# A change to a kernel

A Trainium2 kernel in Tile for eight cores. Each change is traced through the code before it is run; then its result is given, and at the end why.

## The inputs

From the reference program:

~~~python
kernel_name = 'mk_seq_postln_d1_jaxref_r4_ed1e14'
~~~

The reference program's inputs, by name, type and shape, before any split over the cores:

~~~text
L0_attn_x: bfloat16 [8, 512, 256]
L0_attn_Wqkv: bfloat16 [256, 768]
L0_attn_Wout: bfloat16 [256, 256]
L0_ffn_w1_w: bfloat16 [1024, 256]
L0_ffn_w1_s: bfloat16 [1024]
L0_ffn_w2_w: bfloat16 [1024, 256]
L0_ffn_w2_s: bfloat16 [1024]
L0_ffn_h1_w: bfloat16 [1024, 1024]
L0_ffn_h1_s: bfloat16 [1024]
L0_ffn_h2_w: bfloat16 [1024, 1024]
L0_ffn_h2_s: bfloat16 [1024]
L0_ffn_w3_w: bfloat16 [256, 1024]
L0_ffn_w3_s: bfloat16 [256]
~~~

## The kernel

This version passes the check below.

~~~python
import numpy as np
import ml_dtypes
from concourse import mybir, bass
from concourse.libnrt import PhysicalAddress, get_dma_mask_from_physical, logical_to_physical_core_id
BF = mybir.dt.bfloat16
F32 = mybir.dt.float32
ET = mybir.EngineType
AF = mybir.ActivationFunctionType
OP = mybir.AluOpType
def input_shard_spec():
    return {"L0_attn_x": (("core_a", "core_b", "hbm"), None, None)}
def _tables():
    r = np.arange(128) % 32
    d = r % 16
    theta = 1.0 / 10000.0 ** ((d % 8) / 8.0)
    ang = np.arange(512)[None, :] * theta[:, None]
    sign = np.where(d >= 8, -1.0, 1.0)[:, None]
    trig = np.where((r < 16)[:, None], np.cos(ang), sign * np.sin(ang))
    fold = np.zeros((128, 128))
    for g in range(4):
        for o in range(32):
            dd = o if o < 16 else (o - 16 + 8) % 16
            fold[32 * g + dd, 32 * g + o] = 1.0
            fold[32 * g + 16 + (dd + 8) % 16, 32 * g + o] = 1.0
    k, q = np.arange(128)[:, None], np.arange(128)[None, :]
    masks = np.concatenate([q >= k, q < k], axis=1).astype(np.float64)
    return np.concatenate([trig[:, 0:128], fold, np.eye(128), trig[:, 128:], masks], axis=1).astype(ml_dtypes.bfloat16)
def kernel(tc, ins, outs):
    nc = tc.nc
    out = outs[0]
    x = ins["L0_attn_x"]
    consts = nc.inline_tensor(_tables(), name="attn_tables")
    with (
        tc.sbuf_pool(name="w", bufs=1) as wp,
        tc.sbuf_pool(name="work", bufs=4) as sb,
        tc.psum_pool(name="ps_a", bufs=8) as ps_a,
    ):
        cst = wp.tile([128, 768], BF, name="cst")
        cmask = wp.tile([128, 256], BF, name="cmask")
        wq = wp.tile([128, 2, 256], BF, name="wq")
        wk = wp.tile([128, 2, 256], BF, name="wk")
        wv = wp.tile([128, 2, 256], BF, name="wv")
        wout = wp.tile([128, 2, 256], BF, name="wout")
        srow = wp.tile([32, 128], BF, name="srow")
        s3b = wp.tile([128, 256], BF, name="s3b")
        xT = [wp.tile([128, 2, 128], BF, name=f"xT{c}") for c in range(4)]
        w1T = wp.tile([128, 2, 1024], BF, name="w1T")
        w2T = wp.tile([128, 2, 1024], BF, name="w2T")
        h1T = [wp.tile([128, 8, 512], BF, name=f"h1T{i}") for i in range(2)]
        h2T = [wp.tile([128, 8, 512], BF, name=f"h2T{i}") for i in range(2)]
        w3T = wp.tile([128, 8, 256], BF, name="w3T")
        recv = wp.tile([128, 7, 4, 256], BF, name="recv")
        wq_v = ins["L0_attn_Wqkv"].rearrange("(k p) c -> p k c", p=128)
        nc.gpsimd.dma_start(out=wk[:], in_=wq_v[:, :, 256:512])
        nc.sync.dma_start_transpose(xT[0][:], x[0, 0:128])
        nc.scalar.dma_start(out=cst[:, 0:384], in_=consts[:, 0:384])
        nc.gpsimd.dma_start(out=wq[:], in_=wq_v[:, :, 0:256])
        nc.sync.dma_start_transpose(xT[1][:], x[0, 128:256])
        nc.scalar.dma_start(out=cst[:, 384:768], in_=consts[:, 384:768])
        nc.scalar.dma_start(out=wv[:], in_=wq_v[:, :, 512:768])
        nc.sync.dma_start_transpose(xT[2][:], x[0, 256:384])
        nc.sync.dma_start_transpose(xT[3][:], x[0, 384:512])
        nc.gpsimd.dma_start(out=cmask[:], in_=consts[:, 768:1024])
        nc.gpsimd.dma_start(out=wout[:], in_=ins["L0_attn_Wout"].rearrange("(k p) c -> p k c", p=128))
        for i, n in enumerate(("w1", "w2", "h1", "h2")):
            nc.gpsimd.dma_start(out=srow[8 * i : 8 * i + 8, :], in_=ins[f"L0_ffn_{n}_s"].rearrange("(o p) -> o p", p=128))
        nc.gpsimd.dma_start(out=s3b[:], in_=ins["L0_ffn_w3_s"].rearrange("(a c) -> a c", a=1).broadcast_to([128, 256]))
        nc.sync.dma_start_transpose(w1T[:], ins["L0_ffn_w1_w"][:])
        nc.sync.dma_start_transpose(w2T[:], ins["L0_ffn_w2_w"][:])
        for w, n in ((h1T, "h1"), (h2T, "h2")):
            for i in range(2):
                nc.sync.dma_start_transpose(w[i][:], ins[f"L0_ffn_{n}_w"][512 * i : 512 * i + 512, :])
        nc.sync.dma_start_transpose(w3T[:], ins["L0_ffn_w3_w"][:])
        fold, ident = cst[:, 128:256], cst[:, 256:384]
        trig = [cst[:, c : c + 128] for c in (0, 384, 512, 640)]
        zero = wp.tile([128, 512], BF, name="zero")
        nc.vector.memset(zero[:], 0.0)
        mhalf = wp.tile([128, 1], F32, name="mhalf")
        nc.vector.memset(mhalf[:], -0.5)
        eps = wp.tile([128, 1], F32, name="eps")
        nc.vector.memset(eps[:], 1e-5)
        ones = wp.tile([128, 1], BF, name="ones")
        nc.vector.memset(ones[:], 1.0)
        one = wp.tile([128, 1], F32, name="one")
        nc.vector.memset(one[:], 1.0)
        warm = wp.tile([128, 2], F32, name="warm")
        nc.scalar.activation(warm[:, 0:1], one[:], AF.Exp)
        nc.gpsimd.tensor_tensor(warm[:, 1:2], one[:], mhalf[:], OP.pow)
        def spin():
            p = ps_a.tile([128, 512], F32, name="pa")
            nc.tensor.matmul(p[:], zero[:, 0:128], zero[:], start=True, stop=True)
        def preload(i):
            nc.scalar.activation(warm[:, 0:1], one[:], (AF.Silu, AF.Gelu)[i])
        for i in range(6):
            spin()
        vone = [wp.tile([128, 16, 17], BF, name=f"vone{c}") for c in range(4)]
        for c in range(4):
            nc.vector.memset(vone[c][:, :, 16:17], 1.0)
        wdup = [[wp.tile([128, 16, 2, 16], BF, name=f"wdup{w}{k}") for k in range(2)] for w in range(2)]
        for which in (1, 0):
            for k in range(2):
                src = (wq, wk)[which][:, k].rearrange("p (h o d) -> p h o d", o=1, d=16).broadcast_to([128, 16, 2, 16])
                nc.vector.tensor_copy(wdup[which][k][:], src)
        qf, kf, kc, pend = {}, {}, {}, {}
        def halves(split):
            return (slice(0, 2), slice(2, 4)) if split else (slice(0, 4),)
        def project(which, c):
            ps = [ps_a.tile([128, 4, 128], F32, name="pa") for _ in halves(which and c == 0)]
            for t in range(4):
                p = ps[t * len(ps) // 4]
                for k in range(2):
                    nc.tensor.matmul(p[:, t], wdup[which][k][:, 4 * t : 4 * t + 4], xT[c][:, k], start=k == 0, stop=k == 1)
            pend["qk"[which], c] = ps
        def rotate(which, c):
            d = wp.tile([128, 4, 128], BF, name=f"{'qk'[which]}c{c}")
            ps = pend.pop(("qk"[which], c))
            for ts in halves(which and c == 0):
                p = ps[ts.start // 2] if len(ps) > 1 else ps[0]
                tr = trig[c].rearrange("p (o q) -> p o q", o=1).broadcast_to([128, ts.stop - ts.start, 128])
                nc.vector.tensor_tensor(d[:, ts], p[:, ts], tr, OP.mult)
            (qf, kc)[which][c] = d
        def fold_keys(c):
            ps = [ps_a.tile([128, 4, 128], F32, name="pa") for _ in halves(c == 0)]
            for p, ts in zip(ps, halves(c == 0)):
                nc.tensor.matmul(p[:, ts], fold, kc[c][:, ts], start=True, stop=True)
            pend["f", c] = ps
        def fold_copy(c, vec):
            d = wp.tile([128, 4, 128], BF, name=f"kf{c}")
            for p, ts in zip(pend.pop(("f", c)), halves(c == 0)):
                (nc.vector.tensor_copy if vec else nc.scalar.copy)(d[:, ts], p[:, ts])
            kf[c] = d
        def values(c):
            p = ps_a.tile([128, 16, 16], F32, name="pa")
            for k in range(2):
                nc.tensor.matmul(p[:], xT[c][:, k], wv[:, k], start=k == 0, stop=k == 1)
            pend["v", c] = p
        def values_copy(c):
            nc.vector.tensor_copy(vone[c][:, :, 0:16], pend.pop(("v", c))[:])
        x1 = [wp.tile([128, 256], BF, name=f"x1_{c}") for c in range(4)]
        x1T = [wp.tile([128, 2, 256], BF, name=f"x1T{c}") for c in range(2)]
        pts = {}
        def scores(qb, kb):
            s = [ps_a.tile([128, 4, 128], F32, name="pa") for j in range(4)]
            for t in range(4):
                for j in range(4):
                    r = slice(32 * j, 32 * j + 32)
                    nc.tensor.matmul(s[j][:, t], kf[kb][r, t], qf[qb][r, t], start=True, stop=True)
            pend["s", qb, kb] = s
        def exps(qb, kb, jp):
            s = pend["s", qb, kb]
            pt = sb.tile([128, 2, 4, 128], BF, name="pt", bufs=14)
            for jj in range(2):
                nc.scalar.activation(pt[:, jj], s[2 * jp + jj][:], AF.Exp, scale=0.25)
            pts[(qb, kb, jp)] = pt
        def mask(qb, kb, jp, vec):
            ptv = pts[(qb, kb, jp)][:].rearrange("p a b q -> p (a b) q")
            if vec:
                m = cmask[:, 0:128] if qb == kb else cmask[:, 128:256]
                mb = m.rearrange("p (o q) -> p o q", o=1).broadcast_to([128, 8, 128])
                nc.vector.tensor_tensor(ptv, ptv, mb, OP.mult)
            elif qb == kb:
                nc.gpsimd.affine_select(ptv, ptv, [[0, 8], [1, 128]], OP.is_ge, 0.0, base=0, channel_multiplier=-1)
            else:
                nc.gpsimd.affine_select(ptv, ptv, [[0, 8], [-1, 128]], OP.is_gt, 0.0, base=0, channel_multiplier=1)
        def stats(h, root):
            st = sb.tile([128, 6], F32, name="lnst")
            nc.vector.bn_stats(st[:], h)
            mv = sb.tile([128, 2], F32, name="lnmv")
            nc.vector.bn_aggr(mv[:], st[:])
            sd = sb.tile([128, 1], F32, name="lnsd")
            if not root:
                nc.vector.tensor_scalar(sd[:], mv[:, 1:2], 1e-5, None, OP.add)
            return h, mv, sd
        def invert(s, root):
            h, mv, sd = s
            rs = sb.tile([128, 1], F32, name="lnrs")
            if root:
                nc.scalar.activation(sd[:], mv[:, 1:2], AF.Sqrt, bias=eps[:])
                nc.vector.reciprocal(rs[:], sd[:])
            else:
                nc.gpsimd.tensor_tensor(rs[:], sd[:], mhalf[:], OP.pow)
            return h, mv, rs
        def standardize(s, dst):
            h, mv, rs = s
            nc.vector.tensor_scalar(dst, h, mv[:, 0:1], rs[:], OP.subtract, OP.mult)
        po, ots, lns = {}, {}, {}
        rden = wp.tile([128, 4, 16, 1], F32, name="rden")
        okay = wp.tile([128, 64], BF, name="okay")
        flag = wp.tile([1, 1], mybir.dt.int32, name="flag")
        def in_range():
            rf = rden[:].rearrange("p a h o -> p (a h o)")
            c = sb.tile([128, 64], F32, name="clamped")
            nc.vector.tensor_scalar(c[:], rf, 1e-30, 1e25, OP.max, OP.min)
            nc.vector.tensor_tensor(okay[:], c[:], rf, OP.is_equal)
        def count():
            p = ps_a.tile([1, 64], F32, name="pa")
            nc.tensor.matmul(p[:], ones[:], okay[:], start=True, stop=True)
            pend["n"] = p
        def total():
            f = sb.tile([1, 1], F32, name="count")
            nc.vector.tensor_reduce(f[:], pend.pop("n")[:], mybir.AxisListType.X, OP.add)
            nc.vector.tensor_copy(flag[:], f[:])
        def exact(qb):
            o = ps_a.tile([128, 16, 17], F32, name="pa")
            kbs = [kb for kb in (qb - 1, qb) if kb >= 0]
            n = len(kbs)
            for h in range(16):
                t, r = h // 4, slice(32 * (h % 4), 32 * (h % 4) + 32)
                s = ps_a.tile([128, n, 128], F32, name="pa")
                for i, kb in enumerate(kbs):
                    nc.tensor.matmul(s[:, i], qf[qb][r, t], kf[kb][r, t], start=True, stop=True)
                sm = sb.tile([128, n, 128], F32, name="sm", bufs=2)
                nc.scalar.copy(sm[:], s[:])
                for i, kb in enumerate(kbs):
                    if kb == qb:
                        nc.gpsimd.affine_select(sm[:, i], sm[:, i], [[-1, 128]], OP.is_ge, -3e38, base=0, channel_multiplier=1)
                    else:
                        nc.gpsimd.affine_select(sm[:, i], sm[:, i], [[1, 128]], OP.is_gt, -3e38, base=0, channel_multiplier=-1)
                m = sb.tile([128, 1], F32, name="rowmax", bufs=2)
                nc.vector.tensor_reduce(m[:], sm[:].rearrange("p a k -> p (a k)"), mybir.AxisListType.X, OP.max)
                nm = sb.tile([128, 1], F32, name="negmax", bufs=2)
                nc.vector.tensor_scalar(nm[:], m[:], -0.25, None, OP.mult)
                e = sb.tile([128, n, 128], BF, name="pn", bufs=2)
                nc.scalar.activation(e[:], sm[:], AF.Exp, bias=nm[:], scale=0.25)
                tp = ps_a.tile([128, n, 128], BF, name="pa")
                for i in range(n):
                    nc.tensor.transpose(tp[:, i], e[:, i], ident)
                pe_t = sb.tile([128, n, 128], BF, name="pnt", bufs=2)
                nc.vector.tensor_copy(pe_t[:], tp[:])
                for i, kb in enumerate(kbs):
                    nc.tensor.matmul(o[:, h], pe_t[:, i], vone[kb][:, h], start=i == 0, stop=i == n - 1)
            pend["o", qb] = o
        def weigh(qb):
            o = ps_a.tile([128, 16, 17], F32, name="pa")
            kbs = [kb for kb in (qb - 1, qb) if kb >= 0]
            for h in range(16):
                t, j = h // 4, h % 4
                for i, kb in enumerate(kbs):
                    nc.tensor.matmul(o[:, h], pts[(qb, kb, j // 2)][:, j % 2, t], vone[kb][:, h], start=i == 0, stop=i == len(kbs) - 1)
            pend["o", qb] = o
        def normalize(qb):
            o = pend.pop(("o", qb))
            rd = rden[:, qb]
            nc.vector.reciprocal(rd, o[:, :, 16:17])
            on = sb.tile([128, 16, 16], BF, name="on")
            nc.vector.tensor_tensor(on[:], o[:, :, 0:16], rd.broadcast_to([128, 16, 16]), OP.mult)
            po[qb] = on
        def flip(qb):
            ot_p = ps_a.tile([128, 2, 128], BF, name="pa")
            onf = po[qb][:].rearrange("p h d -> p (h d)")
            for k in range(2):
                nc.tensor.transpose(ot_p[:, k], onf[:, 128 * k : 128 * k + 128], ident)
            pend["t", qb] = ot_p
        def flip_copy(qb):
            ot = sb.tile([128, 2, 128], BF, name="ot")
            nc.vector.tensor_copy(ot[:], pend.pop(("t", qb))[:])
            ots[qb] = ot
        def outproj(qb):
            pr = ps_a.tile([128, 256], F32, name="pa")
            for i in range(2):
                nc.tensor.matmul(pr[:, 128 * i : 128 * i + 128], xT[qb][:, i], ident, start=True, stop=False)
                for k in range(2):
                    nc.tensor.matmul(pr[:, 128 * i : 128 * i + 128], ots[qb][:, k], wout[:, k, 128 * i : 128 * i + 128], start=False, stop=k == 1)
            pend["p", qb] = pr
        def stats1(qb):
            lns[qb] = stats(pend.pop(("p", qb))[:], False)
        def invert1(qb):
            lns[qb] = invert(lns[qb], False)
        def norm1(qb):
            standardize(lns.pop(qb), x1[qb][:])
        def flip_x1(qb):
            xp = ps_a.tile([128, 2, 128], BF, name="pa")
            for k in range(2):
                nc.tensor.transpose(xp[:, k], x1[qb][:, 128 * k : 128 * k + 128], ident)
            pend["x", qb] = xp
        def flip_x1_copy(qb):
            nc.vector.tensor_copy(x1T[qb // 2][:, :, 128 * (qb % 2) : 128 * (qb % 2) + 128], pend.pop(("x", qb))[:])
        g0 = wp.tile([128, 8, 512], BF, name="g0")
        g1 = wp.tile([128, 8, 512], BF, name="g1")
        g2 = wp.tile([128, 8, 512], BF, name="g2")
        w3s = wp.tile([128, 8, 256], BF, name="w3s")
        y = [wp.tile([128, 256], BF, name=f"y{i}") for i in range(4)]
        sc = wp.tile([128, 32], F32, name="sc")
        s1h = wp.tile([128, 8], F32, name="s1h")
        s12 = wp.tile([128, 8], F32, name="s12")
        def scales():
            pst = ps_a.tile([128, 32], BF, name="pa")
            nc.tensor.transpose(pst[:], srow[:], ident[0:32, 0:32])
            pend["c"] = pst
        def scales_copy():
            nc.vector.tensor_copy(sc[:], pend.pop("c")[:])
            nc.vector.tensor_scalar(s1h[:], sc[:, 0:8], 0.5, None, OP.mult)
            nc.vector.tensor_tensor(s12[:], s1h[:], sc[:, 8:16], OP.mult)
        def gated(hf, o):
            oc = slice(128 * o, 128 * o + 128)
            p = ps_a.tile([128, 2, 256], F32, name="pa")
            for i, w in enumerate((w1T, w2T)):
                for k in range(2):
                    nc.tensor.matmul(p[:, i], w[:, k, oc], x1T[hf][:, k], start=k == 0, stop=k == 1)
            pend["g", hf, o] = p
        def activate(hf, o):
            a = sb.tile([128, 256], F32, name="ga", bufs=8)
            fn, s = (AF.Tanh, s1h) if hf else (AF.Silu, sc)
            nc.scalar.activation(a[:], pend["g", hf, o][:, 0], fn, scale=s[:, o : o + 1])
            pend["a", hf, o] = a
        def product(hf, o):
            u = sb.tile([128, 256], F32, name="gu", bufs=8)
            nc.vector.scalar_tensor_tensor(u[:], pend["a", hf, o][:], 1.0, pend["g", hf, o][:, 0], OP.add, OP.mult)
            pend["a", hf, o] = u
        def gate(hf, o):
            a, s = pend.pop(("a", hf, o)), s12[:, o : o + 1] if hf else sc[:, 8 + o : 9 + o]
            nc.vector.scalar_tensor_tensor(g0[:, o, 256 * hf : 256 * hf + 256], pend.pop(("g", hf, o))[:, 1], s, a[:], OP.mult, OP.mult)
        def hidden(tk, o, w, src, p=None):
            oc = slice(128 * (o % 4), 128 * (o % 4) + 128)
            if p is None:
                p = ps_a.tile([128, tk.stop - tk.start], F32, name="pa")
            for k in range(8):
                nc.tensor.matmul(p[:], w[o // 4][:, k, oc], src[:, k, tk], start=k == 0, stop=k == 7)
            pend["h", tk.start, o] = p
        def gelu(tk, o, dst, sofs):
            nc.scalar.activation(dst[:, o, tk], pend.pop(("h", tk.start, o))[:], AF.Gelu, scale=sc[:, sofs + o : sofs + o + 1])
        def layer(tk, os, w, src, dst, sofs):
            for o in os:
                hidden(tk, o, w, src)
                gelu(tk, o, dst, sofs)
        lo, hi, both = slice(0, 256), slice(256, 512), slice(0, 512)
        def final(qb):
            hf, c = qb // 2, 128 * (qb % 2)
            p = ps_a.tile([128, 256], F32, name="pa")
            for i in range(2):
                nc.tensor.matmul(p[:, 128 * i : 128 * i + 128], x1T[hf][:, i, c : c + 128], ident, start=True, stop=False)
                for k in range(8):
                    nc.tensor.matmul(p[:, 128 * i : 128 * i + 128], g2[:, k, 128 * qb : 128 * qb + 128], w3s[:, k, 128 * i : 128 * i + 128], start=False, stop=k == 7)
            pend["y", qb] = p
        def stats2(qb, root):
            lns[qb] = stats(pend.pop(("y", qb))[:], root)
        def invert2(qb, root):
            lns[qb] = invert(lns[qb], root)
        def norm2(qb):
            standardize(lns.pop(qb), y[qb][:])
        steps = {
            "K": (lambda c: project(1, c), lambda c: []),
            "Q": (lambda c: project(0, c), lambda c: []),
            "k": (lambda c: rotate(1, c), lambda c: [f"K{c}"]),
            "q": (lambda c: rotate(0, c), lambda c: [f"Q{c}"]),
            "F": (fold_keys, lambda c: [f"k{c}"]),
            "f": (lambda c: fold_copy(c, c > 0), lambda c: [f"F{c}"]),
            "V": (values, lambda c: []),
            "v": (values_copy, lambda c: [f"V{c}"]),
            "S": (scores, lambda q, k: [f"f{k}", f"q{q}"]),
            "E": (exps, lambda q, k, j: [f"S{q}{k}"]),
            "D": (lambda q, k, j: mask(q, k, j, True), lambda q, k, j: [f"E{q}{k}{j}"]),
            "P": (lambda q, k, j: mask(q, k, j, False), lambda q, k, j: [f"E{q}{k}{j}"]),
            "W": (weigh, lambda q: [f"m{q}{k}{j}" for k in (q - 1, q) if k >= 0 for j in (0, 1)] + [f"v{k}" for k in (q - 1, q) if k >= 0]),
            "w": (normalize, lambda q: [f"W{q}"]),
            "T": (flip, lambda q: [f"w{q}"]),
            "t": (flip_copy, lambda q: [f"T{q}"]),
            "O": (outproj, lambda q: [f"t{q}"]),
            "o": (stats1, lambda q: [f"O{q}"]),
            "r": (invert1, lambda q: [f"o{q}"]),
            "A": (norm1, lambda q: [f"r{q}"]),
            "X": (flip_x1, lambda q: [f"A{q}"]),
            "x": (flip_x1_copy, lambda q: [f"X{q}"]),
            "B": (lambda _: in_range(), lambda _: [f"w{c}" for c in range(4)]),
            "N": (lambda _: count(), lambda _: ["B0"]),
            "n": (lambda _: total(), lambda _: ["N0"]),
            "Y": (preload, lambda i: []),
            "Z": (spin, lambda: []),
            "C": (lambda _: scales(), lambda _: []),
            "c": (lambda _: scales_copy(), lambda _: ["C0"]),
            "G": (gated, lambda h, o: [f"x{2 * h}", f"x{2 * h + 1}"]),
            "s": (activate, lambda h, o: [f"G{h}{o}", "c0"]),
            "u": (product, lambda h, o: [f"s{h}{o}"]),
            "h": (gate, lambda h, o: [f"u{h}{o}" if h else f"s{h}{o}"]),
            "H": (lambda h, o: hidden((lo, hi)[h], o, h1T, g0), lambda h, o: [f"h{h}{k}" for k in range(8)]),
            "L": (lambda h, o: gelu((lo, hi)[h], o, g1, 16), lambda h, o: [f"H{h}{o}"]),
        }
        pe = "K0 Q0 F0 K1 S00 Q1 F1 V0 K2 Q2 S11 V1 F2 S10 W0 K3 Q3 S22 T0 F3 V2 O0 S21 W1 C0 Z Z T1 V3 S33 X0 O1 Z S32 Z W2 Z Z X1 Z T2 G00 O2 G01 W3 G02 G03 X2 G04 T3 G05 G06 N0 G07 O3 Z H00 H01 H02 X3 H03 G10 G11 H04 G12 G13 H05 G14 G15 H06 G16 G17 H07"
        act = "f0 E000 E001 E110 E111 E100 E101 E220 E221 E210 E211 E330 E331 E320 E321 Y0 s00 s01 s02 s03 s04 s05 s06 s07 Y1 L00 L01 L02 L03 s10 s11 L04 s12 s13 L05 s14 s15 L06 s16 s17 L07"
        dve = "k0 q0 k1 q1 f1 v0 D000 k2 q2 v1 f2 w0 k3 q3 t0 f3 v2 o0 w1 A0 c0 t1 x0 D211 o1 v3 D331 A1 w2 x1 t2 o2 h00 h01 w3 A2 h02 x2 h03 t3 B0 h04 h05 h06 n0 h07 o3 A3 x3 u10 u11 h10 u12 h11 u13 h12 u14 h13 u15 h14 u16 h15 u17 h16 h17"
        pool = "P001 P110 P111 P100 P101 P220 r0 P221 P210 P330 r1 P320 P321 r2 r3"
        lists, done = [q.split() for q in (pe, act, dve, pool)], set()
        with tc.manual_schedule(engines={ET.PE, ET.Activation, ET.DVE, ET.Pool}):
            while any(lists):
                moved = False
                for q in lists:
                    while q:
                        fn, need = steps[q[0][0]]
                        a = [int(i) for i in q[0][1:]]
                        if not all(n in done for n in need(*a)):
                            break
                        fn(*a)
                        done.add("m" + q[0][1:] if q[0][0] in "DP" else q[0])
                        q.pop(0)
                        moved = True
                assert moved, lists
            nc.gpsimd.tensor_tensor(w3s[:], w3T[:], s3b[:].rearrange("p (o c) -> p o c", o=1).broadcast_to([128, 8, 256]), OP.mult)
            layer(hi, range(8), h1T, g0, g1, 16)
            layer(both, range(2), h2T, g1, g2, 24)
            for o in (2, 3):
                hidden(both, o, h2T, g1)
            open_o = {o: pend["h", 0, o] for o in (2, 3)}
            good = nc.values_load(flag[:], engines=[ET.PE, ET.Activation, ET.DVE, ET.Pool])
            with tc.If(good != 8192, preferred_fallthrough_block=True):
                for c in range(4):
                    exact(c)
                    for fn in (normalize, flip, flip_copy, outproj, stats1, invert1, norm1, flip_x1, flip_x1_copy):
                        fn(c)
                for hf in range(2):
                    for o in range(8):
                        gated(hf, o)
                        activate(hf, o)
                        if hf:
                            product(hf, o)
                        gate(hf, o)
                layer(both, range(8), h1T, g0, g1, 16)
                layer(both, range(2), h2T, g1, g2, 24)
                for o in (2, 3):
                    hidden(both, o, h2T, g1, open_o[o])
            for o in (2, 3):
                gelu(both, o, g2, 24)
            nc.gpsimd.tensor_copy(recv[:, 0, 0, 0:1], g2[:, 3, 0:1])
            layer(lo, range(4, 8), h2T, g1, g2, 24)
            for qb in (0, 1):
                final(qb)
                stats2(qb, False)
                invert2(qb, False)
                norm2(qb)
            layer(hi, range(4, 8), h2T, g1, g2, 24)
            nc.scalar.activation(warm[:, 0:1], one[:], AF.Sqrt)
            final(2)
            stats2(2, True)
            invert2(2, True)
            shift = sb.tile([128, 1], F32, name="shift")
            nc.vector.scalar_tensor_tensor(shift[:], lns[2][1][:, 0:1], -1.0, lns[2][2][:], OP.mult, OP.mult)
            final(3)
            stats2(3, True)
            h, mv, rs = lns.pop(2)
            nc.scalar.activation(y[2][:], h, AF.Identity, bias=shift[:], scale=rs[:])
            invert2(3, True)
            norm2(3)
        o_v = out[:, :, :].rearrange("b (t p) c -> b p t c", p=128)
        with tc.collective(replica_groups=[list(range(8))], shared_outs=[recv[:]], sems=4) as cc:
            for arm in tc.SwitchCoreId([ET.Pool, ET.SP]):
                rank = arm.logical % 8
                if rank == 0:
                    cc.wait_entry_barrier(synchronizes=[recv[:]])
                    total = 0
                    for r in range(1, 8):
                        ph = logical_to_physical_core_id(arm.logical + r, arm.node_id_4, trn_type="TRN2")
                        total += get_dma_mask_from_physical(ph, arm.pa.phys).bit_count()
                    for t in range(4):
                        nc.sync.dma_start(out=o_v[0][:, t], in_=y[t][:])
                        cc.wait_inc(cc.sems[t], total, acquire=[recv[:, :, t]])
                        nc.sync.dma_start(out=o_v[1:8, :, t].rearrange("b p c -> p b c"), in_=recv[:, :, t])
                else:
                    dst = logical_to_physical_core_id(arm.logical - rank, arm.node_id_4, trn_type="TRN2")
                    pa = PhysicalAddress.from_phys(dst)
                    mask_e = get_dma_mask_from_physical(arm.pa.phys, dst)
                    for t in range(4):
                        cc.remote_dma(
                            recv[:, rank - 1, t], y[t][:], remote_sem=cc.sems[t],
                            pid=pa.pnc, routing_id=pa.rid, dma_engine_mask=mask_e,
                        )
~~~

## The check

Each version is built for the chip and then run in the instruction-level simulator with its race detector on. The run must end, and the outputs must be finite and agree with the reference within bounds. A version can fail by a data race, a semaphore race, a deadlock, NaN or inf, wrong values, a read of memory that it has not written, or a refusal by the build. The simulator fills memory that was never written with NaN and refuses most reads of bytes that still belong to an earlier tile. Tile gives a tile its slot at its first write; tiles of one tag take their slots in the order in which the code first writes them, while other ready work may be reordered; a deadlock over slots is found when the kernel is built. The race detector takes semaphore waits and drains, with what follows from them, as order. Queue order serves between TensorE's matmuls and transposes, except in the row-tile case below; on another engine it does not order a compute instruction's write after an earlier compute instruction's read, whatever the distance. It also counts as data races, when nothing orders them, two engines on one PSUM bank and 32-partition quadrant, reads included; two matmuls from different row tiles of one tiling mode into one bank and quadrant; and two Pool instructions in which different Q7 cores both read or both write the same 16 partitions, the cores being counted from each operand's start partition. A wait on an engine's compute instruction covers its earlier compute instructions. Most reads of SBUF or PSUM bytes last written under another tensor's name are refused, padding included.

## Change 1, to the kernel above

~~~diff
--- before.py
+++ after.py
@@ -23,7 +23,7 @@
             fold[32 * g + dd, 32 * g + o] = 1.0
             fold[32 * g + 16 + (dd + 8) % 16, 32 * g + o] = 1.0
     k, q = np.arange(128)[:, None], np.arange(128)[None, :]
-    masks = np.concatenate([q >= k, q < k], axis=1).astype(np.float64)
+    masks = np.concatenate([q >= k, q < k, np.where(q < k, 0.0, -1e30), np.where(q >= k, 0.0, -1e30)], axis=1).astype(np.float64)
     return np.concatenate([trig[:, 0:128], fold, np.eye(128), trig[:, 128:], masks], axis=1).astype(ml_dtypes.bfloat16)
 def kernel(tc, ins, outs):
     nc = tc.nc
@@ -33,10 +33,12 @@
     with (
         tc.sbuf_pool(name="w", bufs=1) as wp,
         tc.sbuf_pool(name="work", bufs=4) as sb,
-        tc.psum_pool(name="ps_a", bufs=8) as ps_a,
+        tc.psum_pool(name="ps_s", bufs=5) as ps_s,
+        tc.psum_pool(name="ps_a", bufs=2) as ps_a,
+        tc.psum_pool(name="ps_o", bufs=1) as ps_o,
     ):
         cst = wp.tile([128, 768], BF, name="cst")
-        cmask = wp.tile([128, 256], BF, name="cmask")
+        cmask = wp.tile([128, 512], BF, name="cmask")
         wq = wp.tile([128, 2, 256], BF, name="wq")
         wk = wp.tile([128, 2, 256], BF, name="wk")
         wv = wp.tile([128, 2, 256], BF, name="wv")
@@ -60,7 +62,7 @@
         nc.scalar.dma_start(out=wv[:], in_=wq_v[:, :, 512:768])
         nc.sync.dma_start_transpose(xT[2][:], x[0, 256:384])
         nc.sync.dma_start_transpose(xT[3][:], x[0, 384:512])
-        nc.gpsimd.dma_start(out=cmask[:], in_=consts[:, 768:1024])
+        nc.gpsimd.dma_start(out=cmask[:], in_=consts[:, 768:1280])
         nc.gpsimd.dma_start(out=wout[:], in_=ins["L0_attn_Wout"].rearrange("(k p) c -> p k c", p=128))
         for i, n in enumerate(("w1", "w2", "h1", "h2")):
             nc.gpsimd.dma_start(out=srow[8 * i : 8 * i + 8, :], in_=ins[f"L0_ffn_{n}_s"].rearrange("(o p) -> o p", p=128))
@@ -105,7 +107,7 @@
         def halves(split):
             return (slice(0, 2), slice(2, 4)) if split else (slice(0, 4),)
         def project(which, c):
-            ps = [ps_a.tile([128, 4, 128], F32, name="pa") for _ in halves(which and c == 0)]
+            ps = [ps_s.tile([128, 4, 128], F32, name="ps") if c == 0 else ps_a.tile([128, 4, 128], F32, name="pa") for _ in halves(which and c == 0)]
             for t in range(4):
                 p = ps[t * len(ps) // 4]
                 for k in range(2):
@@ -139,12 +141,17 @@
         x1 = [wp.tile([128, 256], BF, name=f"x1_{c}") for c in range(4)]
         x1T = [wp.tile([128, 2, 256], BF, name=f"x1T{c}") for c in range(2)]
         pts = {}
+        added = {(1, 0)}
         def scores(qb, kb):
-            s = [ps_a.tile([128, 4, 128], F32, name="pa") for j in range(4)]
+            s = [ps_s.tile([128, 4, 128], F32, name="ps") for j in range(4)]
+            add = (qb, kb) in added
+            neg = cmask[:, 256:384] if qb > kb else cmask[:, 384:512]
             for t in range(4):
+                for j in range(4 * add):
+                    nc.tensor.matmul(s[j][:, t], ident, neg, start=True, stop=False)
                 for j in range(4):
                     r = slice(32 * j, 32 * j + 32)
-                    nc.tensor.matmul(s[j][:, t], kf[kb][r, t], qf[qb][r, t], start=True, stop=True)
+                    nc.tensor.matmul(s[j][:, t], kf[kb][r, t], qf[qb][r, t], start=not add, stop=True)
             pend["s", qb, kb] = s
         def exps(qb, kb, jp):
             s = pend["s", qb, kb]
@@ -206,7 +213,7 @@
             n = len(kbs)
             for h in range(16):
                 t, r = h // 4, slice(32 * (h % 4), 32 * (h % 4) + 32)
-                s = ps_a.tile([128, n, 128], F32, name="pa")
+                s = ps_s.tile([128, n, 128], F32, name="ps")
                 for i, kb in enumerate(kbs):
                     nc.tensor.matmul(s[:, i], qf[qb][r, t], kf[kb][r, t], start=True, stop=True)
                 sm = sb.tile([128, n, 128], F32, name="sm", bufs=2)
@@ -222,7 +229,7 @@
                 nc.vector.tensor_scalar(nm[:], m[:], -0.25, None, OP.mult)
                 e = sb.tile([128, n, 128], BF, name="pn", bufs=2)
                 nc.scalar.activation(e[:], sm[:], AF.Exp, bias=nm[:], scale=0.25)
-                tp = ps_a.tile([128, n, 128], BF, name="pa")
+                tp = ps_s.tile([128, n, 128], BF, name="ps")
                 for i in range(n):
                     nc.tensor.transpose(tp[:, i], e[:, i], ident)
                 pe_t = sb.tile([128, n, 128], BF, name="pnt", bufs=2)
@@ -256,7 +263,7 @@
             nc.vector.tensor_copy(ot[:], pend.pop(("t", qb))[:])
             ots[qb] = ot
         def outproj(qb):
-            pr = ps_a.tile([128, 256], F32, name="pa")
+            pr = ps_o.tile([128, 256], F32, name="po")
             for i in range(2):
                 nc.tensor.matmul(pr[:, 128 * i : 128 * i + 128], xT[qb][:, i], ident, start=True, stop=False)
                 for k in range(2):
@@ -293,7 +300,7 @@
             nc.vector.tensor_tensor(s12[:], s1h[:], sc[:, 8:16], OP.mult)
         def gated(hf, o):
             oc = slice(128 * o, 128 * o + 128)
-            p = ps_a.tile([128, 2, 256], F32, name="pa")
+            p = ps_s.tile([128, 2, 256], F32, name="ps")
             for i, w in enumerate((w1T, w2T)):
                 for k in range(2):
                     nc.tensor.matmul(p[:, i], w[:, k, oc], x1T[hf][:, k], start=k == 0, stop=k == 1)
@@ -313,7 +320,7 @@
         def hidden(tk, o, w, src, p=None):
             oc = slice(128 * (o % 4), 128 * (o % 4) + 128)
             if p is None:
-                p = ps_a.tile([128, tk.stop - tk.start], F32, name="pa")
+                p = ps_s.tile([128, tk.stop - tk.start], F32, name="ps")
             for k in range(8):
                 nc.tensor.matmul(p[:], w[o // 4][:, k, oc], src[:, k, tk], start=k == 0, stop=k == 7)
             pend["h", tk.start, o] = p
@@ -326,7 +333,7 @@
         lo, hi, both = slice(0, 256), slice(256, 512), slice(0, 512)
         def final(qb):
             hf, c = qb // 2, 128 * (qb % 2)
-            p = ps_a.tile([128, 256], F32, name="pa")
+            p = ps_s.tile([128, 256], F32, name="ps")
             for i in range(2):
                 nc.tensor.matmul(p[:, 128 * i : 128 * i + 128], x1T[hf][:, i, c : c + 128], ident, start=True, stop=False)
                 for k in range(8):
@@ -351,7 +358,7 @@
             "E": (exps, lambda q, k, j: [f"S{q}{k}"]),
             "D": (lambda q, k, j: mask(q, k, j, True), lambda q, k, j: [f"E{q}{k}{j}"]),
             "P": (lambda q, k, j: mask(q, k, j, False), lambda q, k, j: [f"E{q}{k}{j}"]),
-            "W": (weigh, lambda q: [f"m{q}{k}{j}" for k in (q - 1, q) if k >= 0 for j in (0, 1)] + [f"v{k}" for k in (q - 1, q) if k >= 0]),
+            "W": (weigh, lambda q: [("E" if (q, k) in added else "m") + f"{q}{k}{j}" for k in (q - 1, q) if k >= 0 for j in (0, 1)] + [f"v{k}" for k in (q - 1, q) if k >= 0]),
             "w": (normalize, lambda q: [f"W{q}"]),
             "T": (flip, lambda q: [f"w{q}"]),
             "t": (flip_copy, lambda q: [f"T{q}"]),
@@ -375,10 +382,10 @@
             "H": (lambda h, o: hidden((lo, hi)[h], o, h1T, g0), lambda h, o: [f"h{h}{k}" for k in range(8)]),
             "L": (lambda h, o: gelu((lo, hi)[h], o, g1, 16), lambda h, o: [f"H{h}{o}"]),
         }
-        pe = "K0 Q0 F0 K1 S00 Q1 F1 V0 K2 Q2 S11 V1 F2 S10 W0 K3 Q3 S22 T0 F3 V2 O0 S21 W1 C0 Z Z T1 V3 S33 X0 O1 Z S32 Z W2 Z Z X1 Z T2 G00 O2 G01 W3 G02 G03 X2 G04 T3 G05 G06 N0 G07 O3 Z H00 H01 H02 X3 H03 G10 G11 H04 G12 G13 H05 G14 G15 H06 G16 G17 H07"
-        act = "f0 E000 E001 E110 E111 E100 E101 E220 E221 E210 E211 E330 E331 E320 E321 Y0 s00 s01 s02 s03 s04 s05 s06 s07 Y1 L00 L01 L02 L03 s10 s11 L04 s12 s13 L05 s14 s15 L06 s16 s17 L07"
-        dve = "k0 q0 k1 q1 f1 v0 D000 k2 q2 v1 f2 w0 k3 q3 t0 f3 v2 o0 w1 A0 c0 t1 x0 D211 o1 v3 D331 A1 w2 x1 t2 o2 h00 h01 w3 A2 h02 x2 h03 t3 B0 h04 h05 h06 n0 h07 o3 A3 x3 u10 u11 h10 u12 h11 u13 h12 u14 h13 u15 h14 u16 h15 u17 h16 h17"
-        pool = "P001 P110 P111 P100 P101 P220 r0 P221 P210 P330 r1 P320 P321 r2 r3"
+        pe = "K0 Q0 F0 K1 S00 Q1 F1 K2 S11 Q2 V0 S10 V1 F2 W0 K3 S22 T0 Q3 F3 V2 O0 S21 W1 V3 T1 X0 S33 O1 S32 C0 X1 G00 G01 W2 G02 G03 T2 G04 W3 O2 G05 T3 G06 X2 O3 G07 N0 X3 Z H00 H01 H02 G10 G11 H03 G12 G13 H04 G14 G15 H05 G16 G17 H06 H07"
+        act = "f0 E000 E001 E110 E111 E100 E101 E220 E221 E210 E211 E330 E331 E320 E321 Y0 s00 s01 s02 s03 s04 s05 s06 s07 Y1 L00 L01 L02 s10 s11 L03 s12 s13 L04 s14 s15 L05 s16 s17 L06 L07"
+        dve = "k0 q0 k1 q1 f1 k2 q2 v0 v1 f2 w0 k3 t0 q3 o0 f3 v2 w1 A0 v3 t1 x0 o1 c0 A1 x1 w2 t2 o2 h00 h01 w3 A2 h02 t3 x2 h03 o3 B0 h04 A3 h05 n0 x3 h06 h07 u10 u11 h10 u12 h11 u13 h12 u14 h13 u15 h14 u16 h15 u17 h16 h17"
+        pool = "P000 P001 P110 P111 P220 r0 P221 P210 r1 P211 P330 P331 P320 P321 r2 r3"
         lists, done = [q.split() for q in (pe, act, dve, pool)], set()
         with tc.manual_schedule(engines={ET.PE, ET.Activation, ET.DVE, ET.Pool}):
             while any(lists):
~~~

### Trace

1. Hunks in order.
- `_tables`: two additive masks appended, so the table is 768+512 = 1280 columns.
- Pools: `ps_a` with 8 becomes `ps_s` 5, `ps_a` 2, `ps_o` 1. `cmask` becomes 512 columns and its DMA reads `768:1280`.
- `project`: tag "ps" for c == 0, otherwise "pa".
- `scores`: tag "ps"; for (1,0) an `ident` x `neg` matmul precedes each score.
- `exact` (s, tp), `gated`, `hidden`, `final`: tag "ps". `outproj`: tag "po".
- `W` waits on `E` instead of `m` for (1,0).
- All four lists are reordered: D000, D211 and D331 become Pool steps, P100 and P101 go, and several Z go.

2. Table and space. The trig head, fold, eye and trig tail fill 128+128+128+384 = 768 columns, and four 128-column masks end at 1280. `consts[:, 768:1280]` matches the 512 columns of `cmask`. -1e30 is finite in bf16. PSUM takes 5+2+1 = 8 banks; the largest tile, [128,4,128] F32, is 2048 bytes, one bank. SBUF grows by 512 bytes per partition. Closed.

3. Mask values. The score tile is [key, query], since `kf` is stationary. For (1,0), `qb > kb` picks `cmask[:, 256:384]`, which is 0 where q < k and -1e30 elsewhere. The removed P100 kept `-q + k > 0`, the same set. `ident.T @ neg` is `neg` exactly; a score added to -1e30 stays about -1e30, and `AF.Exp` with scale 0.25 gives 0. No product is inf or NaN. `cmask` and `cst` are both written by DMAs under those names before the matmuls, and Tile orders the reads after them.

4. Accumulation bits. For t = 0, four `start=True, stop=False` identity matmuls write s[0..3][:,0], and four `start=not add` = False scores follow. For t = 1, `start=True` into s[j] clears the whole bank's bits. Does that lose column block 0? The Trainium skill's PSUM page says that bits, not data, are cleared, and block 0 had its last add before t = 1 began. At t = 1 the set bits are those of block 1, and its score adds. The same holds through t = 3. Closed.

5. Row tiles. s[j] now receives a 128-row identity matmul and a 32-row matmul at row 32j with no semaphore between them. Is that a forbidden pair? The check counts "different row tiles of one tiling mode"; the two here are of different modes, K = 128 against K = 32. Only row tile j among the 32-row tiles enters bank s[j]. The skill's tensor page states that MATMULs start and end in program order. The earlier lists also had `Z S32` and `Z Z T1 V3 S33` in one pool, where a reader-less full-array spin could leave its bank to a 32-row score. The stated rule does not reach this pair; some doubt remains about how queue order is judged "across row tiles".

6. Slots of "pa", two of them. First writes run F0a F0b K1 Q1 F1 K2 Q2 V0 V1 F2 W0 K3 T0 Q3 F3 V2 W1 V3 T1 X0 C0 X1 W2 T2 W3 T3 X2 N0 X3 Z. After f0 on ACT, the DVE readers run k1 q1 f1 k2 q2 v0 v1 f2 w0 k3 t0 q3 f3 v2 w1 v3 t1 x0 c0 x1 w2 t2 w3 t3 x2 n0 x3: the same order. The tight place is `t0 q3 o0 f3 v2` against `T0 Q3 F3 V2 O0`. F3 takes T0's slot after t0, and V2 takes Q3's after q3; both are before o0, so PE reaches O0. X0 needs v3's release and A0, which precedes v3. A0 needs r0 behind P220, thus S22, which PE issues before O0. N0 needs t3 and B0; o3 ahead of B0 needs O3, which is before N0. Z needs n0, which A3 and h05 precede, both satisfied by earlier PE work. No cycle.

7. Slot of "po", one. `standardize` reads the PSUM tile too, so each O waits for the previous A. O1 needs A0; r0 does not need O1. O2 needs A1, already required by X1. O3 needs A2, already required by X2. r1 sits behind P210, hence S21, issued before O1. r2 and r3 sit behind P321, hence S32, issued before O2. No cycle.

8. Slots of "ps", five. K0 takes two and Q0 one, freed by k0 and q0. Score groups S00 S11 S10 S22 S21 S33 S32 match the ACT order of E; each group of four gets the spare slot and the previous group's released ones. Would shifted banks let different row tiles meet? Each reuse waits for the exp that read the old tile, so no. G00 takes the spare slot and G01..G04 take S32's. G05 needs h00, behind o2, and O2 is before G05. G06 needs h01; G07 needs h02, which A2 and w3 precede, both needing only earlier PE steps.

9. Later "ps" trips. H00 H01 H02 G10 G11 fill the five. H03, G12 and G13 take those of L00, L01 and L02. H04 needs h10 (u10, u11: G10, G11). G14 needs h11, behind u12, s12, G12. G15 needs L03. H05 needs h12, behind u13. G16 needs h13, behind u14, s14, G14 and L04. G17 needs L04. H06 needs h14, behind u15 and G15. H07 needs h15, behind u16, s16, L05 and G16. All those PE steps come earlier. Taking any free slot only loosens this.

10. The tail and the `If`. Two "ps" tiles stay open for o = 2, 3, leaving three. `exact` uses s and tp in turn, with o in "pa"; flips use the other "pa" slot or the one freed by `normalize`. `gated` with its gate, and `layer`, go one tile at a time in matching engine order. `final(2)` and `final(3)` hold two of five. Closed.

11. Lists and Pool. Masked blocks: P000 P001 P110 P111 P220 P221 P210 P211 P330 P331 P320 P321, twelve tiles, plus (1,0) by addition: all fourteen. `W1` finds "E100" and "E101" in `done`, since E steps are added under their own names. "pt" has 14 slots for 14 tiles. `affine_select` works in SBUF from partition 0, so each Q7 core keeps its own partitions. The greedy loop's needs are met in the orders of steps 6 to 9, so `assert moved` holds.

12. Weighing. No slot cycle, no unwritten read and no mask error was found. The riskiest new access is the 32-row score added onto the 128-row identity result in s[j]; `start=not add` with one row tile per bank, and the check's wording about one tiling mode, close it. The forecast is a pass, with a data race at that pair as the remaining doubt.

Verdict before the run: it passes the check (chance of passing: 86 in 100).

### Result

The version passed the check.

## Why change 1 passed

A near version deadlocked:

~~~text
concourse.bass_interp.DeadlockException: Deadlock detected!
Tile pa_468 (needed by I-469, InstMatmult from kernel.py::269) is waiting for a slot of tag 'pa' (without tag= or offset=, a tile's tag is its name) of pool 'ps_a' (bufs=2); all of that tag's slots are held by pa_459, pa_461.
If the tiles on a line above must be live at the same time, raise bufs= for their tag or give some of them another tag.
Core 0, ins I-470, InstMatmult from kernel.py::271 deadlocked waiting for instruction I-469, InstMatmult from kernel.py::269 to start in instruction I-470
[cut]
~~~

From that version to this one (the hunks that bear on the fault; 2 others are left out):

~~~diff
--- before.py
+++ after.py
@@ -34,6 +34,7 @@
         tc.sbuf_pool(name="w", bufs=1) as wp,
         tc.sbuf_pool(name="work", bufs=4) as sb,
-        tc.psum_pool(name="ps_s", bufs=6) as ps_s,
+        tc.psum_pool(name="ps_s", bufs=5) as ps_s,
         tc.psum_pool(name="ps_a", bufs=2) as ps_a,
+        tc.psum_pool(name="ps_o", bufs=1) as ps_o,
     ):
         cst = wp.tile([128, 768], BF, name="cst")
@@ -265,5 +264,5 @@
             ots[qb] = ot
         def outproj(qb):
-            pr = ps_a.tile([128, 256], F32, name="pa")
+            pr = ps_o.tile([128, 256], F32, name="po")
             for i in range(2):
                 nc.tensor.matmul(pr[:, 128 * i : 128 * i + 128], xT[qb][:, i], ident, start=True, stop=False)
@@ -384,7 +383,7 @@
             "L": (lambda h, o: gelu((lo, hi)[h], o, g1, 16), lambda h, o: [f"H{h}{o}"]),
         }
-        pe = "K0 Q0 F0 K1 S00 Q1 F1 K2 S11 Q2 V0 S10 V1 F2 W0 K3 S22 Q3 T0 F3 V2 O0 S21 W1 V3 C0 X0 T1 S33 O1 S32 X1 G00 G01 W2 G02 G03 T2 G04 W3 O2 G05 T3 G06 X2 O3 G07 N0 X3 Z H00 H01 H02 G10 G11 H03 G12 G13 H04 G14 G15 H05 G16 G17 H06 H07"
+        pe = "K0 Q0 F0 K1 S00 Q1 F1 K2 S11 Q2 V0 S10 V1 F2 W0 K3 S22 T0 Q3 F3 V2 O0 S21 W1 V3 T1 X0 S33 O1 S32 C0 X1 G00 G01 W2 G02 G03 T2 G04 W3 O2 G05 T3 G06 X2 O3 G07 N0 X3 Z H00 H01 H02 G10 G11 H03 G12 G13 H04 G14 G15 H05 G16 G17 H06 H07"
         act = "f0 E000 E001 E110 E111 E100 E101 E220 E221 E210 E211 E330 E331 E320 E321 Y0 s00 s01 s02 s03 s04 s05 s06 s07 Y1 L00 L01 L02 s10 s11 L03 s12 s13 L04 s14 s15 L05 s16 s17 L06 L07"
-        dve = "k0 q0 k1 q1 f1 k2 q2 v0 f2 v1 w0 k3 t0 q3 o0 f3 v2 w1 A0 t1 x0 v3 c0 o1 A1 x1 w2 t2 o2 h00 h01 w3 A2 h02 t3 x2 h03 o3 B0 h04 A3 h05 n0 x3 h06 h07 u10 u11 h10 u12 h11 u13 h12 u14 h13 u15 h14 u16 h15 u17 h16 h17"
+        dve = "k0 q0 k1 q1 f1 k2 q2 v0 v1 f2 w0 k3 t0 q3 o0 f3 v2 w1 A0 v3 t1 x0 o1 c0 A1 x1 w2 t2 o2 h00 h01 w3 A2 h02 t3 x2 h03 o3 B0 h04 A3 h05 n0 x3 h06 h07 u10 u11 h10 u12 h11 u13 h12 u14 h13 u15 h14 u16 h15 u17 h16 h17"
         pool = "P000 P001 P110 P111 P220 r0 P221 P210 r1 P211 P330 P331 P320 P321 r2 r3"
         lists, done = [q.split() for q in (pe, act, dve, pool)], set()
~~~

The riskiest point is `O0`, issued after `T0 Q3 F3 V2` while `dve` reads `t0 q3 o0 f3 v2`. `F3` and `V2` then hold both "pa" slots, and their readers `f3 v2` stand behind `o0`. The line that keeps it right is `pr = ps_o.tile([128, 256], F32, name="po")`: `O0` takes a bank of its own, `o0` runs, and `f3 v2` free "pa" for `W1`. The single "po" bank comes from `bufs=6` going to `bufs=5` for "ps".

The near version drew `pr` from "pa" with `bufs=2`. Its message has a Matmult at `kernel.py::269` waiting for "pa"; by the hunk's numbering that is the `ident` matmul of `outproj`. The holders `pa_459, pa_461` are `F3` and `V2`: with one number for each tile and each instruction in the order in which the greedy loop issues them, `F3` (one matmul) takes 459 and 460, `V2` (two) 461 to 463, `t0` and `q3` 464 to 467, and the `pr` of `O0` is 468. `o0` waits for `O0`, `O0` for `f3` or `v2`, and those for `o0`.

The deciding rule is in the code and the message: a tag's slot frees only after its readers, and each engine's list keeps its order. Near lists `V3 C0 X0` against `x0 v3 c0` show a second cycle (not run); the new orders `V3 T1 X0` and `v3 t1 x0` remove it.

The trace in hindsight. The forecast was right. Steps 6 and 7 decided it: step 6 singled out `t0 q3 o0 f3 v2` against `T0 Q3 F3 V2 O0`, and step 7 checked the one "po" slot against `A0`, `A1` and `A2`. Recounted: 5+2+1 banks, 1280 table columns, twelve Pool-masked tiles plus two added ones, and the "pa" first writes in the same order as their readers. Step 5 rested on its reading of "one tiling mode" for a 128-row identity matmul followed by a 32-row score in one bank; the pass settles that doubt for the checker, not for the chip.

To carry over. When PSUM is split into small pools under fixed engine lists, write each tag's first writes beside its readers' order: a tile whose reader precedes the readers of all current holders needs a slot of its own or another place in the lists.
